# A change to a kernel

A Trainium2 kernel in raw Bass. Each change is traced through the code before it is run; then its result is given, and at the end why.

## The inputs

From the reference program:

~~~python
kernel_name = 'mk_gnn_resnorm_d1_gnn_r8_0c3a28'
_drawn_inputs = setup_inputs
def setup_inputs(seed: int=0):
    np.random.seed(seed)
    _w = jnp.asarray
    def _rec_inputs():
        import jax
        import jax.numpy as jnp
        _gk = jax.random.key(seed)
        x = -0.000202 + 1 * jax.random.normal(jax.random.fold_in(_gk, 1), (12500, 128), jnp.float32)
        src = jax.random.randint(jax.random.fold_in(_gk, 2), (200000,), 0, 12500, jnp.int32)
        dst = jnp.minimum((12500 * jax.random.uniform(jax.random.fold_in(_gk, 3), (200000,)) ** 2.0).astype(jnp.int32), 99999)
        _o = jnp.argsort(dst, stable=True)
        src = src[_o]
        dst = dst[_o]
        edge_attr_128 = 7.68618e-05 + 1.00005 * jax.random.normal(jax.random.fold_in(_gk, 11), (200000, 128), jnp.float32)
        return (x, src, dst, edge_attr_128)
    x, src, dst, edge_attr_128 = _rec_inputs()
    def _L0_gnn_setup():
        import jax, jax.numpy as jnp
        import numpy as np
        HIDDEN = 128
        HEADS = 8
        HEAD_DIM = HIDDEN // HEADS
        N_NODES = 6250
        N_EDGES = 62500
        key = jax.random.key(seed)
        ks = jax.random.split(key, 12)
        s = 1.0 / np.sqrt(HIDDEN)
        inp = {'edge_state': jax.random.normal(ks[0], (N_NODES, HIDDEN), jnp.float32), 'lg_edge_index': jax.random.randint(ks[1], (2, N_EDGES), 0, N_NODES, jnp.int64), 'angle_emb': jax.random.normal(ks[2], (N_EDGES, HIDDEN), jnp.float32), 'Wq': jax.random.normal(ks[3], (HIDDEN, HIDDEN), jnp.float32) * s, 'bq': jnp.zeros((HIDDEN,), jnp.float32), 'Wk': jax.random.normal(ks[4], (HIDDEN, HIDDEN), jnp.float32) * s, 'bk': jnp.zeros((HIDDEN,), jnp.float32), 'Wv': jax.random.normal(ks[5], (HIDDEN, HIDDEN), jnp.float32) * s, 'bv': jnp.zeros((HIDDEN,), jnp.float32), 'We': jax.random.normal(ks[6], (HIDDEN, HIDDEN), jnp.float32) * s, 'Wskip': jax.random.normal(ks[7], (HIDDEN, HIDDEN), jnp.float32) * s, 'bskip': jnp.zeros((HIDDEN,), jnp.float32), 'Wbeta': jax.random.normal(ks[8], (3 * HIDDEN, 1), jnp.float32) * s, 'ln_gamma': jnp.ones((HIDDEN,), jnp.float32), 'ln_beta': jnp.zeros((HIDDEN,), jnp.float32)}
        return inp
    _L0_gnn_all = _L0_gnn_setup()
    _L0_gnn_in = {k: v for k, v in _L0_gnn_all.items() if k in ('Wq', 'bq', 'Wk', 'bk', 'Wv', 'bv', 'We', 'Wskip', 'bskip', 'Wbeta', 'ln_gamma', 'ln_beta')}
    del _L0_gnn_all
    return {'x': x, 'src': src, 'dst': dst, 'edge_attr_128': edge_attr_128, 'L0_gnn_Wq': _L0_gnn_in['Wq'], 'L0_gnn_bq': _L0_gnn_in['bq'], 'L0_gnn_Wk': _L0_gnn_in['Wk'], 'L0_gnn_bk': _L0_gnn_in['bk'], 'L0_gnn_Wv': _L0_gnn_in['Wv'], 'L0_gnn_bv': _L0_gnn_in['bv'], 'L0_gnn_We': _L0_gnn_in['We'], 'L0_gnn_Wskip': _L0_gnn_in['Wskip'], 'L0_gnn_bskip': _L0_gnn_in['bskip'], 'L0_gnn_Wbeta': _L0_gnn_in['Wbeta'], 'L0_gnn_ln_gamma': _L0_gnn_in['ln_gamma'], 'L0_gnn_ln_beta': _L0_gnn_in['ln_beta']}
def setup_inputs(seed=0):
    import zlib
    import numpy as np
    out = dict(_drawn_inputs(seed))
    spreads = {'L0_gnn_bq': (0.0, 0.386),
     'L0_gnn_bk': (0.0, 0.8),
     'L0_gnn_bv': (0.0, 0.1),
     'L0_gnn_bskip': (0.0, 0.1),
     'L0_gnn_ln_gamma': (1.0, 0.2),
     'L0_gnn_ln_beta': (0.0, 0.1)}
    factors = {}
    for name, (base, spread) in spreads.items():
        noise = np.random.default_rng([zlib.crc32(name.encode()), seed]).standard_normal(out[name].shape)
        drawn = base * np.exp(spread * noise) if base else spread * noise
        out[name] = jnp.asarray(drawn.astype(out[name].dtype))
    for name, factor in factors.items():
        out[name] = (out[name] * factor).astype(out[name].dtype)
    return out
~~~

## The kernel

This version passes the check below. Parts that the changes do not touch are left out, as marked.

~~~python
import math
from contextlib import ExitStack
import concourse.bass as bass
from concourse import mybir
F32 = mybir.dt.float32
BF16 = mybir.dt.bfloat16
I32 = mybir.dt.int32
ALU = mybir.AluOpType
ACT = mybir.ActivationFunctionType
AX_X = mybir.AxisListType.X
RMAX = bass.bass_isa.ReduceOp.max
P = 128
H = 8
D = 16
C = H * D
N_NODES = 12500
N_EDGES = 200000
TILES_G = 4
EDGES_G = TILES_G * P
TILES_Q = 2 * TILES_G
PAIRS = 2 * -(-N_EDGES // (4 * EDGES_G))
# ... lines 22 to 27 stand in the diff
AC = C + H
PAIR = TILES_Q * P
FP = PAIRS // 2
FK = GROUPS // FP
# ... lines 32 to 45 left out
UNITS = OUT_BLOCKS // 2
ALL_UNITS = UNITS + 2
# ... lines 48 to 50 left out
STAGES = ("xr", "seen", "gate", "keep", "mix", "inv1", "off1", "unit", "turn", "bend", "lift", "back", "rows", "spread", "inv2",
# ... lines 52 to 55 left out
STEPS = PAIRS + 22
def plan():
    at, ready = {}, []
    p0 = 0
    for u in range(ALL_UNITS):
        if u < UNITS:
            done = PAIRS * math.sqrt(min(1.0, (u + 1) * UW / N_NODES))
# ... lines 63 to 69 stand in the diff
        for stage, delta in zip(STAGES, DELTAS):
            step += delta
            if stage == "out" and step + 2 <= PAIRS:
# ... lines 73 to 79 stand in the diff
    build = dict(zip(free, range(Q_AHEAD, Q_UNITS)))
    for q in range(PAIRS):
        rows = UW * max([Q_AHEAD] + [u + 1 for t, u in build.items() if t + 5 <= q])
        assert rows >= min(N_NODES + P, KEPT * (2 * q + 2) + P)
    return build
def build(nc, xT, x, eaT, srcT, dstT, dst, edgeT, w, out):
    ctx = ExitStack()
    with ctx:
        def sb(name, shape, dt=F32):
            return ctx.enter_context(nc.sbuf_tensor(name, shape, dt))
        def ps(name, shape):
            return ctx.enter_context(nc.psum_tensor(name, shape, F32))
        def sem(name):
            return ctx.enter_context(nc.semaphore(name))
        kv_tab = nc.dram_tensor("kv_tab", (ROWS, 2 * C), F32).ap()
        q_tab = nc.dram_tensor("q_tab", (ROWS, C), F32).ap()
        sum_tab = nc.dram_tensor("sum_tab", (ROWS, AC), F32).ap()
        first_tab = nc.dram_tensor("first_tab", (GROUPS, AC), F32).ap()
# ... lines 98 to 106 left out
        wt = wt_ps[:, 0:2 * TILES_Q * H].rearrange("p (a t h) -> p a t h", a=4, t=TILES_G)
# ... lines 108 to 129 left out
        first = sb("first", [1, GROUPS])
        first_b = sb("first_b", [P, GROUPS])
# ... lines 132 to 134 left out
        flag = sb("flag", [P, 1], I32)
        lows = sb("lows", [P, PAIRS])
# ... lines 137 to 142 stand in the diff
        hot_ne = sb("hot_ne", [P, 4, EDGES_G])
        dist_en = sb("dist_en", [P, 2, TILES_G, P], BF16)
        hot_en = sb("hot_en", [P, 4, TILES_G, P])
        kve = sb("kve", [P, 4, TILES_G, 2, C])
# ... lines 147 to 153 left out
        wv = sb("wv", [P, 4, TILES_G, AC])
        sums = sb("sums", [P, 4, AC])
        ends = sb("ends", [P, 2])
        edge_i = sb("edge_i", [FP, 4, FK], I32)
        edge_f = sb("edge_f", [FP, 4, FK])
        highs = sb("highs", [FP, FK])
        gaps = sb("gaps", [FP, 3, FK])
        unit_end = sb("unit_end", [FP, 1])
        again = sb("again", [FP, FK])
        put_i = sb("put_i", [FP, FK], I32)
        pair_id = sb("pair_id", [FP, PAIRS])
        own = sb("own", [FP, 2, PAIRS])
        own_junk = sb("own_junk", [FP, 2, PAIRS])
        alike = sb("alike", [FP, FK, GROUPS])
        lower = sb("lower", [FP, FK, GROUPS])
        negs = sb("negs", [FP, 2 + FK])
        scales = sb("scales", [FP, 2 + FK])
        firsts = prod[0:FP, :, :].rearrange("p s e -> p (s e)")[:, 0:FK * AC].rearrange("p (k c) -> p k c", k=FK)
        base = kv[0:FP, 0, :, :].rearrange("p t c -> p (t c)")[:, 0:FK * AC].rearrange("p (k c) -> p k c", k=FK)
        g_kve = kve[:, 2, 0, :, :]
        g_kv = kv[:, 0, 0, :]
        g_q = kv[:, 0, 1, 0:C]
# ... lines 176 to 182 left out
        g_own = kve[:, 0, :, :, :].rearrange("p t a c -> p (t a) c")
        g_peers = kve[:, 1, :, :, :].rearrange("p t a c -> p (t a) c")
# ... lines 185 to 209 left out
        u_sum = part(4, 2, AC)
# ... lines 211 to 231 left out
        assert carve[0] <= TILES * H
# ... lines 233 to 235 left out
        spot_x = kv[0:FP, 1, :, :].rearrange("p t c -> p (t c)")[:, 0:FK * C].rearrange("p (k c) -> p k c", k=FK)
        h_sum = wv[:, 0, 0, :]
        h_xt = ea[:, 0, 0:P]
        h_xr = kv[:, 0, 0, 0:CG]
        h_mix = kv[:, 1, 0, 0:C]
        h_bent = kv[:, 2, 0, 0:P]
        h_row = kv[:, 3, 0, 0:C]
        h_junk = kv[:, 0, 1, 0:C]
        h_rz = kv[:, 0, 2, 0:H]
        h_gate = kv[:, 1, 2, 0:8]
        h_bn = kv[:, 2, 2, 0:6]
        h_mv = kv[:, 3, 2, 0:2]
        h_var = kv[:, 3, 3, 0:4]
# ... lines 249 to 273 left out
        wide_ok = sem("wide_ok")
        ea_ld = [sem(f"ea_ld{p}") for p in range(2)]
# ... lines 276 to 281 stand in the diff
        maxb_ok = sem("maxb_ok")
        sum_ok = sem("sum_ok")
# ... lines 284 to 289 left out
        sums_ok = sem("sums_ok")
        kve_ok = sem("kve_ok")
# ... lines 292 to 294 left out
        negp_ok = sem("negp_ok")
        max_ok = sem("max_ok")
# ... lines 297 to 309 stand in the diff
        firsts_ld = sem("firsts_ld")
        firsts_ok = sem("firsts_ok")
# ... lines 312 to 315 left out
        sums_st = sem("sums_st")
        rows_ld = [sem(f"rows_ld{p}") for p in range(2)]
# ... lines 318 to 368 left out
        store_free = sem("store_free")
# ... lines 370 to 372 left out
        kv_rows = kv_tab.rearrange("(r p b) c -> p r (b c)", p=P, b=TB)
        ahead_rows = q_tab[0:Q_AHEAD * UW, :].rearrange("(r p b) c -> p r (b c)", p=P, b=TB)
        sum_rows = sum_tab.rearrange("(b p) c -> p b c", p=P)
# ... lines 376 to 381 left out
        G_OWN, G_EXP, G_WV, G_DVE = 4, 18, 20, 23
        H_DVE, H_ACT, H_PE = 15, 10, 3
# ... lines 384 to 389 stand in the diff
            return P if u < UNITS else FP
        def q_blocks(r):
# ... lines 392 to 395 left out
        def unit_sums(u):
            return u_sum[:, u % 4, :, :] if u < UNITS else base[:, 2 * (u - UNITS):2 * (u - UNITS) + 2, :]
        xr_to = sum_ps[0][:, AC:AC + 2 * CG].rearrange("p (k c) -> p k c", k=2)
        turn_to = sum_ps[1][:, AC:AC + UW].rearrange("p (k c) -> p k c", k=2)
        spot_to = e_ps[0][:, 0:FK * FP].rearrange("p (k c) -> p k c", k=FK)
# ... lines 401 to 405 left out
        def _(sp):
# ... lines 407 to 450 left out
            def window(g):
                return sp.value_load(dst_all[0:1, g * TILES_G:g * TILES_G + 1], min_val=0, max_val=N_NODES)
# ... lines 453 to 456 left out
            def load_row(q):
                if q >= 2:
                    sp.wait_ge(hotne_ok, 2 * q - 2)
                sp.dma_start(row_b[:, q % 2, :], rel_row[:, q * PAIR:(q + 1) * PAIR].to_broadcast([P, PAIR])
                             ).then_inc(row_ld[q % 2], 16)
            def load_queries(q):
# ... lines 463 to 469 stand in the diff
            def store(g):
                w0 = window(g)
                if g:
                    sp.wait_ge(sums_st, 16 * g)
                else:
                    sp.wait_ge(zero_st, 32)
                sp.sem_inc(store_free, 1)
                sp.wait_ge(sums_ok, g + 1)
                sp.dma_start(later_rows[bass.ds(w0, KEPT), :], sums[1:1 + KEPT, g % 4, :]).then_inc(sums_st, 16)
            def store_first(q):
                par = q % 2
                sp.dma_start(first_tab[2 * q:2 * q + 2, :].rearrange("(one u) c -> one u c", one=1),
                             sums[0:1, 2 * par:2 * par + 2, :]).then_inc(rows_st[par], 16)
            def load_firsts():
                for p in range(2):
# ... lines 485 to 491 stand in the diff
                    sp.wait_ge(back_mm, u - 7)
# ... lines 493 to 501 stand in the diff
            load_edges(0)
            sp.wait_ge(rel_st, 16)
# ... lines 504 to 512 left out
            with sp.If(grouped):
                for q in range(2):
                    load_queries(q)
# ... lines 516 to 521 stand in the diff
                    if 4 <= q < PAIRS + 4:
                        store(2 * q - 8)
                    if q - 5 in build:
# ... lines 525 to 528 left out
                        store_queries(build[q - 4])
                    if q > 2 and q + 1 in build:
                        load_nodes(build[q + 1])
# ... lines 532 to 545 stand in the diff
                    sp.wait_ge(rows_out[p], 16 * ((UNITS + 3 - p) // 4))
                sp.wait_ge(spot_out, 16 * FK)
            with sp.Else():
# ... lines 549 to 562 left out
            with sp.If(general):
# ... lines 564 to 567 left out
                def tile_load(t):
                    sp.dma_start(g_ea, eaT[:, bass.ds(t * P, P)]).then_inc(g_ld, 16)
                    sp.dma_start(g_dst, dst_line[:, bass.ds(t * P, P)].to_broadcast([P, P])).then_inc(g_ld, 16)
# ... lines 571 to 578 left out
                with sp.Fori(0, OUT_BLOCKS) as b:
# ... lines 580 to 582 left out
                    sp.sem_inc(store_free, 1)
                    sp.dma_start(out[bass.ds(b * P, P), :], h_row).then_inc(h_st, 16)
                    sp.wait_ge(h_st, 16 * b + 16)
                    sp.sem_inc(store_free, 1)
        @block.gpsimd
        def _(pool):
# ... lines 589 to 602 left out
                pool.wait_ge(tab_st[r], 16 * len(range(r, TAB_ROUNDS, TSLOTS)))
            def gather(q):
# ... lines 605 to 629 stand in the diff
                        in_offset=bass.IndirectOffsetOnAxis(ap=edge_i[:, 0, k:k + 1], axis=0),
                    ).then_inc(base_ld, 16)
            pool.wait_ge(wide_steps, 2)
            pool.partition_all_reduce(spread[:, 2:4], spread[:, 0:2], P, RMAX).then_inc(spread_ok, 1)
            with pool.If(grouped):
                pool.wait_ge(put_ok, 1)
                for p in range(4):
                    pool.wait_ge(rows_out[p], 16 * ((UNITS + 3 - p) // 4))
                for k in range(FK):
                    u = UNITS + k // 2
                    if k % 2 == 0:
                        pool.wait_ge(norm_ok, u + 1)
                    pool.indirect_dma_start(
                        out=out[:, :], out_offset=bass.IndirectOffsetOnAxis(ap=put_i[:, k:k + 1], axis=0),
                        in_=u_row[0:FP, u % 4, k % 2, :], in_offset=None, bounds_check=OUT_BLOCKS * P - 1, oob_is_err=False,
# ... lines 645 to 647 left out
            with pool.If(general):
                def tile_rows(t):
                    pool.sem_inc(g_go, 1)
# ... lines 651 to 653 left out
                    pool.sem_inc(g_go, 1)
                    for k, (to, table, col) in enumerate(((g_kv, kv_tab, 0), (g_q, q_tab, 1), (g_old, sum_tab, 1),
                                                          (g_old_max[:, :], max_tab, 1))):
                        pool.indirect_dma_start(
                            out=to, out_offset=None, in_=table[:, :],
# ... lines 659 to 661 left out
                    pool.sem_inc(g_go, 1)
                    for k, (table, of) in enumerate(((sum_tab, g_new), (max_tab, g_max[:, :]))):
                        pool.indirect_dma_start(
                            out=table[:, :], out_offset=bass.IndirectOffsetOnAxis(ap=g_put[:, :], axis=0),
# ... lines 666 to 678 left out
        def _(pe):
# ... lines 680 to 691 left out
            pe.matmul(max_ps[:, 0:GROUPS], ones_f[:, :], first[:, :], start=True, stop=True).then_inc(first_mm, 1)
# ... lines 693 to 700 left out
            def edge_part(q, par, u, i, first_use):
                g = 2 * q + u
# ... lines 703 to 709 stand in the diff
                                   start=True, stop=True)
                mm.then_inc(e_ok, 1)
            def q_spread(q, par, u, i, first_use):
# ... lines 713 to 718 left out
                for t in range(TILES_G):
                    mm = pe.matmul(q_ps[u][:, t * P:(t + 1) * P], hot_ne[:, 2 * par + u, t * P:(t + 1) * P],
                                   q_win[:, 2 * par + u, :], start=True, stop=True)
                mm.then_inc(q_ok, 1)
# ... lines 723 to 735 left out
            seen = {"xr": 0, "turn": 0, "back": 0, "query": 0}
            def make_queries(r):
                pe.wait_ge(xq_ld[r % 4], 16 * len(range(r, Q_AHEAD - 1, -4)))
                n = q_blocks(r)
                pe.matmul(xr_to[:, 0:n, 0:C], ones_b[:, :], bias3[:, CG:CG + C].unsqueeze(1).to_broadcast([BIAS_K, n, C]),
# ... lines 741 to 746 left out
            def project(u, t):
                m = height(u)
                if u < UNITS:
                    pe.wait_ge(rows_ld[u % 2], 32 * (u // 2 + 1))
                else:
                    pe.wait_ge(spot_ev, u - UNITS + 1)
                pe.wait_ge(sums_ok, min(2 * t - 3, GROUPS))
                if u:
                    pe.wait_ge(xr_ev, u)
                pe.matmul(xr_to[0:m, :, :], ones_b[:, 0:m], bias3[:, 0:CG].unsqueeze(1).to_broadcast([BIAS_K, 2, CG]),
# ... lines 757 to 760 left out
                seen["xr"] = u + 1
            def turn_free(t):
                pe.wait_ge(sums_ok, min(2 * t - 2, GROUPS))
# ... lines 764 to 775 left out
            def turn_back(u, t):
                m = height(u)
# ... lines 778 to 784 stand in the diff
                mm.then_inc(back_mm, 1)
                seen["back"] = u + 1
            def node_sums(q, par, u, first_use=False):
                g = 2 * q + u
                s = 2 * par + u
                if u == 0:
                    if seen["xr"]:
                        pe.wait_ge(xr_ev, seen["xr"])
                    if seen["query"]:
                        pe.wait_ge(qrow_ev, seen["query"])
                    for n in due("xr", q + 1):
                        project(n, q + 1)
                    if q + 1 in build:
                        if q:
                            pe.wait_ge(sums_ok, 2 * q - 1)
                        make_queries(build[q + 1])
                else:
# ... lines 802 to 805 left out
                    for n in due("turn", q + 1):
                        turn(n, q + 1)
                    for n in due("back", q + 1):
# ... lines 809 to 812 left out
                if not first_use:
                    pe.wait_ge(sums_ok, g - 1)
                for t in range(TILES_G):
                    mm = pe.matmul(sum_ps[u][:, 0:AC], hot_en[:, s, t, :], wv[:, s, t, :], start=(t == 0),
                                   stop=(t == TILES_G - 1))
                mm.then_inc(sum_ok, 1)
            def step(q, par, i, sums=True, first_use=False, last=False, top=True, spread=True):
# ... lines 820 to 822 left out
                if not last:
                    for u in range(2):
                        edge_part(q + 1, 1 - par, u, i + par, False)
                if not last:
# ... lines 827 to 832 left out
            with pe.If(grouped):
# ... lines 834 to 849 left out
                for q in range(PAIRS - ROUND, PAIRS):
                    step(q, q % 2, q // 2, last=q == PAIRS - 1, spread=q - LAG + 1 < PAIRS - LAG)
# ... lines 852 to 855 left out
                def fix_sums():
                    pe.wait_ge(mask_ok, 2 * FK + 2)
                    pe.wait_ge(prod_ok, GROUPS)
                    pe.wait_ge(firsts_ok, 2)
                    for k in range(FK):
                        for m in range(FK):
                            mm = pe.matmul(q_ps[k // 2][0:FP, (k % 2) * AC:(k % 2 + 1) * AC], alike[:, m, k:GROUPS:FK],
                                           firsts[:, m, :], start=(m == 0), stop=(m == FK - 1))
# ... lines 864 to 870 stand in the diff
                for t in range(PAIRS + 1, STEPS):
                    for n in due("xr", t):
                        project(n, t)
                    for n in due("turn", t):
                        turn(n, t)
                    for n in due("back", t):
# ... lines 877 to 908 left out
        def _(act):
# ... lines 910 to 915 left out
            def edge_distance(q, u, first_use=False):
# ... lines 917 to 919 left out
                for t in range(TILES_G):
                    last = act.activation(dist_en[:, u, t, :], iota_n[:, :], ACT.Abs,
                                          bias=neg_rel[:, bass.ds(g * TILES_G + t, 1)])
                last.then_inc(disten_ok, 1)
# ... lines 924 to 933 left out
            def weights(q, par, copies, reuse=True):
# ... lines 935 to 938 left out
                act.wait_ge(hotne_ok, min(2 * q + 4, GROUPS))
# ... lines 940 to 946 left out
            def sums_out(q, par, u, i=None):
                g = 2 * q + u
                act.wait_ge(sum_ok, g + 1)
                if i is not None:
                    act.wait_ge(sums_st, 16 * (g - 3))
                    act.wait_ge(rows_st[par], 16 * i)
                act.copy(sums[:, 2 * par + u, :], sum_ps[u][:, 0:AC]).then_inc(sums_ok, 1)
# ... lines 954 to 978 left out
            def gate_exp(u):
# ... lines 980 to 982 left out
                for k in range(2):
                    last = act.activation(u_gate[0:m, 1, u % 8, k:k + 1], u_gate[0:m, 0, u % 8, k:k + 1], ACT.Exp,
                                          scale=-1.0, bias=u_xr[0:m, u % 3, k, C:CG])
                last.then_inc(gexp_ok, 1)
            def keep(u):
                m = height(u)
                act.wait_ge(gate_ready, u + 1)
                for k in range(2):
                    last = act.mul(unit_sums(u)[0:m, k, 0:C], unit_sums(u)[0:m, k, 0:C], u_gate[0:m, 4, u % 8, k:k + 1])
                last.then_inc(keep_ok, 1)
# ... lines 993 to 1001 left out
            def normal(u, which, rows, done):
                m = height(u)
                act.wait_ge(off_ok[which], u + 1)
                for k in range(2):
                    last = act.activation(rows[0:m, k, :], rows[0:m, k, :], ACT.Identity,
                                          bias=u_off[0:m, which, u % 8, k:k + 1], scale=u_inv[0:m, which, u % 8, k:k + 1])
                last.then_inc(done, 1)
# ... lines 1009 to 1030 left out
            def spot_out_of_bank():
                act.wait_ge(spot_mm, 1)
                for v in range(2):
                    u = UNITS + v
                    act.wait_ge(back_mm, u - 7)
                    act.copy(u_xt[:, u % 8, :, 0:FP], spot_to[:, 2 * v:2 * v + 2, :]).then_inc(spot_ev, 1)
            def step(q, par, i, first=None):
# ... lines 1038 to 1048 left out
                if first == 0:
                    act.wait_ge(maxb_ok, 1)
                    act.copy(used_b[:, 0:LAG + 1], neg_ps.to_broadcast([P, LAG + 1])).then_inc(negm_ok, 1)
# ... lines 1052 to 1113 left out
        def _(dve):
# ... lines 1115 to 1117 left out
            dve.tensor_scalar(ident[:, :], iota_pn[:, :], 0.0, None, ALU.is_equal).then_inc(ident_ok, 1)
# ... lines 1119 to 1122 left out
            def table_rows(r):
                if r >= TSLOTS:
                    dve.wait_ge(tab_st[r % TSLOTS], 16 * (r // TSLOTS))
                for b in range(TB):
                    bank = tab_banks[r % 2 * TB + b]
                    dve.wait_ge(tab_mm, r * TB + b + 1)
                    if r < Q_ROUNDS:
                        dve.tensor_tensor(q_ahead[:, r, b, :], bank[:, 2 * C:3 * C], b_kvq[:, 2 * C:3 * C], ALU.add)
                    dve.tensor_tensor(tab_buf[:, r % TSLOTS, b, :], bank[:, 0:2 * C], b_kvq[:, 0:2 * C], ALU.add
# ... lines 1132 to 1135 left out
            dve.tensor_copy(first[:, :], dst_all[0:1, 0:TILES:TILES_G]).then_inc(setup, 1)
# ... lines 1137 to 1142 left out
            dve.tensor_copy(first_b[:, :], max_ps[:, 0:GROUPS]).then_inc(setup, 1)
            dve.wait_ge(setup, 4)
            rows4 = dst_rows_f.rearrange("p (g e) -> p g e", e=EDGES_G)
            dve.tensor_tensor(rel_rows[:, :].rearrange("p (g e) -> p g e", e=EDGES_G), rows4,
                              rows4[:, :, 0:1].to_broadcast([PAIRS // 2, 4, EDGES_G]),
# ... lines 1148 to 1150 left out
            rel3 = neg_rel[:, :].rearrange("p (g t) -> p g t", t=TILES_G)
            dve.tensor_tensor(rel3, first_b[:, :].unsqueeze(2).to_broadcast([P, GROUPS, TILES_G]), rel3,
# ... lines 1153 to 1158 left out
            dve.tensor_copy(edge_f[:, :, :], edge_i[:, :, :]).then_inc(gap_ok, 1)
            dve.wait_ge(iota_ok, 4)
            dve.tensor_scalar(unit_end[:, :], part_id[0:FP, :], float(UW), float(UW - 1), ALU.mult, ALU.add).then_inc(gap_ok, 1)
# ... lines 1162 to 1165 left out
            dve.wait_ge(gap_ok, 2)
            dve.tensor_tensor(gaps[:, 2, :], unit_end[:, :].to_broadcast([FP, FK]), edge_f[:, 3, :], ALU.subtract
                              ).then_inc(gap_ok, 1)
# ... lines 1169 to 1180 stand in the diff
            dve.tensor_reduce(bad[:, 1:2], neg_rel[:, :], AX_X, ALU.min, negate=True).then_inc(low_ok, 1)
            dve.wait_ge(low_ok, 3)
            dve.tensor_scalar(bad[:, 1:2], bad[:, 1:2], float(-KEPT), None, ALU.add).then_inc(setup, 1)
# ... lines 1184 to 1189 left out
            dve.tensor_tensor(w_out[:, :], wbeta[:, 0, :], wbeta[:, 2, :], ALU.add).then_inc(gate_ok, 1)
            dve.tensor_tensor(w_skip[:, :], wbeta[:, 2, :], wbeta[:, 1, :], ALU.subtract).then_inc(gate_ok, 1)
            dve.wait_ge(gate_ok, 2)
            dve.tensor_tensor_reduce(skip_junk[:, :], wskip[:, 0:C], w_skip[:, :], 1.0, 0.0, ALU.mult, ALU.add,
# ... lines 1194 to 1197 left out
            dve.tensor_tensor_reduce(skip_junk[0:BIAS_K, :], bskip[0:BIAS_K, :], w_skip[0:BIAS_K, :], 1.0, 0.0, ALU.mult,
                                     ALU.add, bias_row[:, C:CG]).then_inc(wskip_ok, 1)
# ... lines 1200 to 1211 left out
            for k in range(1, BIAS_K):
                dve.wait_ge(bias_ok, 4 + k)
                dve.scalar_tensor_tensor(bias3[:, :], bias_part[:, k, :], ident[0:BIAS_K, k:k + 1], bias3[:, :], ALU.mult,
                                         ALU.add).then_inc(bias_ok, 1)
            dve.wait_ge(bad_ok, 1)
            dve.tensor_scalar(flag[:, :], bad_all[:, :], 0.0, None, ALU.is_le).then_inc(flag_ok, 1)
            dve.wait_ge(flag_ok, 1)
            grouped = dve.value_load(flag[0:1, 0:1], min_val=0, max_val=1)
# ... lines 1220 to 1237 stand in the diff
                                  q_ps[u][:, :].rearrange("p (t c) -> p t c", c=C),
                                  kve[:, s, :, 0, :], ALU.mult).then_inc(prod_ok, 1)
            def logits(q, par, u):
# ... lines 1241 to 1244 left out
                dve.tensor_reduce(ring[:, q % ROUND, u * (TILES_G * H):(u + 1) * (TILES_G * H)],
                                  prod[:, u, :].rearrange("p (h d) -> p h d", d=D), AX_X, ALU.add).then_inc(logit_ok, 1)
# ... lines 1247 to 1263 left out
            def weighted(q, par, u, reuse):
# ... lines 1265 to 1269 left out
                dve.tensor_tensor(wv[:, s, :, 0:C].rearrange("p t (h d) -> p t h d", d=D),
                                  kve[:, s, :, 1, :].rearrange("p t (h d) -> p t h d", d=D),
                                  wt[:, s, :, :].unsqueeze(3).to_broadcast([P, TILES_G, H, D]),
                                  ALU.mult).then_inc(wv_ok, 1)
            def node_one_hot(q, par, u, i, reuse=True):
# ... lines 1275 to 1277 left out
                if reuse:
                    dve.wait_ge(q_ok, g - 3)
                dve.tensor_tensor(hot_ne[:, 2 * par + u, :], row_b[:, par, u * EDGES_G:(u + 1) * EDGES_G],
                                  row_id.to_broadcast([P, EDGES_G]), ALU.is_equal).then_inc(hotne_ok, 1)
            def attention(u):
                m = height(u)
                rows = unit_sums(u)
                if u < UNITS:
                    dve.wait_ge(rows_ld[u % 2], 32 * (u // 2 + 1))
                else:
                    dve.wait_ge(fix_ok, FK)
# ... lines 1289 to 1298 left out
                for k in range(2):
                    last = dve.tensor_tensor_reduce(u_junk[0:m, k, :], rows[0:m, k, 0:C], w_out[0:m, :], 1.0, 0.0, ALU.mult,
                                                    ALU.add, u_gate[0:m, 0, u % 8, k:k + 1])
                last.then_inc(score_ok, 1)
            def gate(u):
                m = height(u)
                dve.wait_ge(gexp_ok, u + 1)
                dve.tensor_scalar(u_gate[0:m, 2, u % 8, :], u_gate[0:m, 1, u % 8, :], 1.0, None, ALU.add).then_inc(gden_ok, 1)
# ... lines 1307 to 1311 left out
            def statistics(u, which, rows):
                m = height(u)
                s = 2 * (u % 8)
                for k in range(2):
                    last = dve.bn_stats(u_bn[0:m, which, s + k, :], rows[0:m, k, :])
                last.then_inc(bn_ok[which], 1)
                dve.wait_ge(bn_ok[which], u + 1)
                for k in range(2):
                    last = dve.bn_aggr(u_mv[0:m, which, s + k, :], u_bn[0:m, which, s + k, :])
                last.then_inc(mv_ok[which], 1)
# ... lines 1322 to 1327 left out
            def mix(u):
# ... lines 1329 to 1332 left out
                for k in range(2):
                    last = dve.scalar_tensor_tensor(u_mix[0:m, u % 3, k, :], u_xr[0:m, u % 3, k, 0:C],
                                                    u_gate[0:m, 3, u % 8, k:k + 1], unit_sums(u)[0:m, k, 0:C],
                                                    ALU.mult, ALU.add)
                last.then_inc(mix_ok, 1)
                dve.wait_ge(mix_ok, u + 1)
                statistics(u, 0, u_mix[:, u % 3, :, :])
            def lift(u):
                m = height(u)
                dve.wait_ge(bend_ok, u + 1)
                dve.scalar_tensor_tensor(u_bent[:, u % 3, :, 0:m], u_xt[:, u % 8, :, 0:m], 2.0, u_bent[:, u % 3, :, 0:m],
                                         ALU.mult, ALU.add).then_inc(lift_ok, 1)
# ... lines 1345 to 1347 left out
            def unit_part(t):
# ... lines 1349 to 1360 left out
                for u in due("mix", t):
# ... lines 1362 to 1381 left out
            with dve.If(grouped):
                dve.tensor_copy(row_id, part_id[:, :]).then_inc(rowid_ok, 1)
                dve.wait_ge(rowid_ok, 1)
                for k in range(FK):
                    dve.tensor_scalar(alike[:, k, :], first_b[0:FP, :], edge_f[:, 0, k:k + 1], None, ALU.is_equal
                                      ).then_inc(mask_ok, 1)
                    dve.tensor_scalar(lower[:, k, :], first_b[0:FP, :], edge_f[:, 0, k:k + 1], BIG, ALU.is_ge,
                                      ALU.mult).then_inc(mask_ok, 1)
                for c in range(2):
                    dve.tensor_scalar(own[:, c, :], pair_id[:, :], float(c), None, ALU.is_equal).then_inc(mask_ok, 1)
# ... lines 1392 to 1403 left out
                def own_scales():
                    dve.wait_ge(mask_ok, 2 * FK + 2)
# ... lines 1406 to 1416 stand in the diff
                def scale_firsts():
                    dve.wait_ge(scales_ok, 1)
# ... lines 1419 to 1424 left out
                def fix_base():
                    dve.wait_ge(base_ld, 16 * FK)
                    for k in range(FK):
                        dve.wait_ge(fix_mm, k + 1 if k % 2 else k + 2)
                        dve.scalar_tensor_tensor(base[:, k, :], base[:, k, :], scales[:, 2 + k:3 + k],
                                                 q_ps[k // 2][0:FP, (k % 2) * AC:(k % 2 + 1) * AC], ALU.mult, ALU.add
                                                 ).then_inc(fix_ok, 1)
                for t in range(PAIRS, STEPS):
# ... lines 1433 to 1442 left out
            dve.tensor_tensor(spread[:, 0:1], spread[:, 2:3], spread[:, 3:4], ALU.add).then_inc(wide_steps, 1)
            dve.wait_ge(wide_steps, 3)
            dve.tensor_scalar(wide[:, :], spread[:, 0:1], RANGE, 0.0, ALU.is_le, ALU.is_equal).then_inc(wide_ok, 1)
            dve.wait_ge(wide_ok, 1)
            general = dve.value_load(wide[0:1, 0:1], min_val=0, max_val=1)
            def general_tile(t):
# ... lines 1449 to 1457 left out
                link(dve.tensor_tensor(g_kve, g_kv.rearrange("p (a c) -> p a c", a=2),
                                       e_ps[0][:, 0:C].unsqueeze(1).to_broadcast([P, 2, C]), ALU.add))
                link(dve.tensor_tensor(g_prod, g_kve[:, 0, :], g_q, ALU.mult))
                link(dve.tensor_reduce(g_logit[:, :], g_prod.rearrange("p (h d) -> p h d", d=D), AX_X, ALU.add))
# ... lines 1462 to 1494 left out
            with dve.If(general):
# ... lines 1496 to 1498 left out
                with dve.Fori(0, OUT_BLOCKS) as b:
# ... lines 1500 to 1506 left out
                    tied(dve.tensor_tensor(by_head, by_head, h_rz.unsqueeze(2).to_broadcast([P, H, D]), ALU.mult), 3)
                    tied(dve.tensor_tensor_reduce(h_junk, h_sum[:, 0:C], w_out[:, :], 1.0, 0.0, ALU.mult, ALU.add,
                                                  h_gate[:, 0:1]), 4)
                    dve.wait_ge(h_act, H_ACT * b + 2)
                    tied(dve.tensor_scalar(h_gate[:, 2:3], h_gate[:, 1:2], 1.0, None, ALU.add), 5)
                    tied(dve.reciprocal(h_gate[:, 3:4], h_gate[:, 2:3]), 6)
                    tied(dve.tensor_scalar(h_gate[:, 4:5], h_gate[:, 3:4], -1.0, 1.0, ALU.mult, ALU.add), 7)
                    dve.wait_ge(h_act, H_ACT * b + 3)
                    tied(dve.scalar_tensor_tensor(h_mix, h_xr[:, 0:C], h_gate[:, 3:4], h_sum[:, 0:C], ALU.mult, ALU.add), 8)
                    tied(dve.bn_stats(h_bn, h_mix), 9)
                    dve.sem_inc(stats_in, 1)
# ... lines 1518 to 1521 left out
                    tied(dve.scalar_tensor_tensor(h_bent, h_xt, 2.0, h_bent, ALU.mult, ALU.add), 12)
                    dve.wait_ge(h_pe, H_PE * b + 3)
                    tied(dve.bn_stats(h_bn, e_ps[0][:, 0:C]), 13)
                    dve.sem_inc(stats_in, 1)
# ... lines 1526 to 1529 left out
def kernel(**inputs):
# ... lines 1531 to 1536 left out
    ea[:, :N_EDGES] = np.asarray(inputs["edge_attr_128"]).T
    src = np.zeros(EDGES, np.int32)
    src[:N_EDGES] = inputs["src"]
    dst = np.full(EDGES, N_NODES, np.int32)
    dst[:N_EDGES] = inputs["dst"]
# ... lines 1542 to 1548 stand in the diff
        "x": x, "xT": np.ascontiguousarray(x.T), "eaT": ea,
        "srcT": np.ascontiguousarray(src.reshape(TILES, P).T),
        "dstT": np.ascontiguousarray(dst.reshape(TILES, P).T),
        "dst": dst, "edgeT": np.ascontiguousarray(edges.reshape(4, FP, FK).transpose(1, 0, 2)),
# ... lines 1553 to 1564 left out
~~~

## The check

Each version is built for the chip and then run in the instruction-level simulator with its race detector on. The run must end, and the outputs must be finite and agree with the reference within bounds. A version can fail by a data race, a semaphore race, a deadlock, NaN or inf, wrong values, a read of memory that it has not written, or a refusal by the build. The simulator fills memory that was never written with NaN and refuses most reads of bytes that still belong to an earlier tile.

## Change 1, to the kernel above

~~~diff
--- before.py
+++ after.py
@@ -22,6 +22,8 @@
 GROUPS = 2 * PAIRS
 TILES = GROUPS * TILES_G
 EDGES = TILES * P
+REAL_TILES = -(-N_EDGES // P)
+REAL_GROUPS = -(-REAL_TILES // TILES_G)
 BLOCKS = 99
 ROWS = BLOCKS * P
 OUT_BLOCKS = 98
@@ -63,7 +65,7 @@
             p0 = max(p0 + 1, math.ceil(done + 5.2))
             if p0 < PAIRS + 4:
                 p0 += p0 % 2
-            ready.append(min(GROUPS, 2 * p0 - 8))
+            ready.append(min(REAL_GROUPS, 2 * p0 - 8))
         else:
             p0 += 1
         step = p0
@@ -73,7 +75,7 @@
                 step += 2
             at.setdefault(stage, {}).setdefault(step, []).append(u)
     last = max(max(steps) for steps in at.values())
-    assert last < STEPS and max(ready) == GROUPS
+    assert last < STEPS and max(ready) == REAL_GROUPS == GROUPS - 1
     return at, ready
 def query_plan():
     free = [t for t in range(1, PAIRS) if t not in plan()[0]["xr"]]
@@ -137,6 +139,7 @@
         spread = sb("spread", [P, 4])
         wide = sb("wide", [P, 1], I32)
         kv = sb("kv", [P, 4, TILES_G, 2 * C])
+        kv_spare = sb("kv_spare", [P, 2 * C])
         ea = sb("ea", [P, 2, 2 * EDGES_G])
         row_b = sb("row_b", [P, 2, 2 * EDGES_G], BF16)
         q_win = sb("q_win", [P, 4, C])
@@ -276,6 +279,7 @@
         row_ld = [sem(f"row_ld{p}") for p in range(2)]
         qw_ld = [sem(f"qw_ld{p}") for p in range(2)]
         kv_ld = [sem(f"kv_ld{s}") for s in range(4)]
+        head_ld = [sem(f"head_ld{k}") for k in range(3)]
         e_ok = sem("e_ok")
         q_ok = sem("q_ok")
         topT_ok = sem("topT_ok")
@@ -297,13 +301,10 @@
         hoten_ok = sem("hoten_ok")
         wv_ok = sem("wv_ok")
         rows_st = [sem(f"rows_st{p}") for p in range(2)]
-        load_free = sem("load_free")
         edge_ld = sem("edge_ld")
         gap_ok = sem("gap_ok")
-        again_ok = sem("again_ok")
         put_ok = sem("put_ok")
         mask_ok = sem("mask_ok")
-        lower_ok = sem("lower_ok")
         end_ok = sem("end_ok")
         negs_ok = sem("negs_ok")
         scales_ok = sem("scales_ok")
@@ -384,6 +385,14 @@
         at, ready = plan()
         build = query_plan()
         SPOT_STEP = [t for t, us in at["xr"].items() if UNITS in us][0]
+        def kve_head(q):
+            return 3 * q + 1
+        def head_rows(q):
+            return kv_spare[:, :] if q % 3 == 2 else kv[:, 2 * (q % 3), 0, :]
+        def kve_count(g):
+            return 3 * (g // 2) + 2 + g % 2
+        def real_tiles(g):
+            return max(0, min(TILES_G, REAL_TILES - g * TILES_G))
         def due(stage, t):
             return at[stage].get(t, [])
         def height(u):
@@ -463,7 +472,7 @@
                 nodes = [window(2 * q + u) for u in range(2)]
                 if q >= 2:
                     sp.wait_ge(q_ok, 2 * q - 2)
-                    sp.sem_inc(load_free, 1)
+                    sp.sem_inc(store_free, 1)
                 for u in range(2):
                     sp.dma_start(q_win[:, 2 * (q % 2) + u, :], q_tab[bass.ds(nodes[u], P), :]
                                  ).then_inc(qw_ld[q % 2], 16)
@@ -485,7 +494,6 @@
                     sp.wait_ge(rows_st[p], 16 * (PAIRS // 2))
                 sp.dma_start(firsts[:, :, :], first_tab.rearrange("(p k) c -> p k c", k=FK)).then_inc(firsts_ld, 16)
             def load_unit(u):
-                sp.wait_ge(sums_st, 16 * ready[u])
                 if u >= 4:
                     sp.wait_ge(mix_ok, u - 3)
                 if u >= 8:
@@ -493,9 +501,10 @@
                 if u >= 2:
                     sp.wait_ge(att_ok, u - 1)
                     sp.wait_ge(xr_mm, u - 1)
-                sp.dma_start(u_sum[:, u % 4, :, :], sum_rows[:, 2 * u:2 * u + 2, :]).then_inc(rows_ld[u % 2], 16)
                 sp.dma_start(u_xt[:, u % 8, :, :], xT[:, u * UW:(u + 1) * UW].rearrange("p (k c) -> p k c", k=2)
                              ).then_inc(rows_ld[u % 2], 16)
+                sp.wait_ge(sums_st, 16 * ready[u])
+                sp.dma_start(u_sum[:, u % 4, :, :], sum_rows[:, 2 * u:2 * u + 2, :]).then_inc(rows_ld[u % 2], 16)
             def store_unit(u):
                 sp.wait_ge(norm_ok, u + 1)
                 sp.dma_start(out_rows[:, 2 * u:2 * u + 2, :], u_row[:, u % 4, :, :]).then_inc(rows_out[u % 4], 16)
@@ -516,6 +525,8 @@
                 for r in range(Q_AHEAD, Q_AHEAD + 3):
                     load_nodes(r)
                 load_row(2)
+                held = []
+                last_loads = {PAIRS + 4: [u for u in range(UNITS) if ready[u] == REAL_GROUPS]}
                 for q in range(2, STEPS):
                     if q < PAIRS:
                         load_edges(q)
@@ -532,14 +543,20 @@
                     if q + 1 < PAIRS:
                         load_row(q + 1)
                     if 4 <= q < PAIRS + 4:
-                        store(2 * q - 7)
+                        if 2 * q - 7 < REAL_GROUPS:
+                            store(2 * q - 7)
                         store_first(q - 4)
                     if q == PAIRS + 4:
                         load_firsts()
-                    for u in due("xr", q):
-                        if u < UNITS:
-                            load_unit(u)
-                    for u in due("out", q):
+                    for u in due("xr", q) if q < PAIRS + 4 else last_loads.pop(q, []):
+                        load_unit(u)
+                    late = due("out", q)
+                    if PAIRS < q < PAIRS + 4:
+                        held.extend(late)
+                        late = []
+                    elif q == PAIRS + 4:
+                        late = held + late
+                    for u in late:
                         if u < UNITS:
                             store_unit(u)
                 for p in range(4):
@@ -605,25 +622,31 @@
                 par = q % 2
                 for u in range(2):
                     s = 2 * par + u
-                    if q >= 2:
-                        pool.wait_ge(kve_ok, 2 * q + u - 3)
                     for t in range(TILES_G):
+                        if q >= 2 and u == 0 and t == 0:
+                            pool.wait_ge(q_ok, 2 * (q - 2) + 2)
+                            if q >= 3:
+                                pool.wait_ge(kve_ok, kve_head(q - 3))
+                        elif q >= 2 and t == 1 - u:
+                            pool.wait_ge(kve_ok, kve_count(2 * q + u - 4))
                         tile = (2 * q + u) * TILES_G + t
+                        if tile >= REAL_TILES:
+                            continue
                         pool.indirect_dma_start(
-                            out=kv[:, s, t, :], out_offset=None, in_=kv_tab[:, :],
+                            out=head_rows(q) if u == t == 0 else kv[:, s, t, :], out_offset=None, in_=kv_tab[:, :],
                             in_offset=bass.IndirectOffsetOnAxis(ap=src_all[:, tile:tile + 1], axis=0),
-                        ).then_inc(kv_ld[s], 16)
+                        ).then_inc(head_ld[q % 3] if u == t == 0 else kv_ld[s], 16)
             with pool.If(grouped):
                 pool.wait_ge(ix_ld, 16)
                 for q in range(PAIRS):
                     gather(q)
-                pool.wait_ge(kve_ok, GROUPS - 2)
+                pool.wait_ge(kve_ok, kve_count(GROUPS - 3))
                 for k in range(FK):
                     pool.indirect_dma_start(
                         out=spot_x[:, k, :], out_offset=None, in_=x[:, :],
                         in_offset=bass.IndirectOffsetOnAxis(ap=edge_i[:, 0, k:k + 1], axis=0),
                     ).then_inc(spot_ld, 16)
-                pool.wait_ge(sums_st, 16 * GROUPS)
+                pool.wait_ge(sums_st, 16 * REAL_GROUPS)
                 for k in range(FK):
                     pool.indirect_dma_start(
                         out=base[:, k, :], out_offset=None, in_=sum_tab[:, :],
@@ -703,7 +726,7 @@
                 if u == 0:
                     pe.wait_ge(ea_ld[par], 16 * (i + 1))
                 if not first_use:
-                    pe.wait_ge(kve_ok, g - 1)
+                    pe.wait_ge(kve_ok, kve_count(g - 2))
                 for t in range(TILES_G):
                     mm = pe.matmul(e_ps[u][:, t * P:(t + 1) * P],
                                    ea[:, par, (u * TILES_G + t) * P:(u * TILES_G + t + 1) * P], we[:, :],
@@ -778,7 +801,7 @@
                 pe.wait_ge(lift_ok, u + 1)
                 turn_free(t)
                 if back_step[u] >= PAIRS + 2:
-                    pe.wait_ge(kve_ok, GROUPS)
+                    pe.wait_ge(kve_ok, kve_count(GROUPS - 1))
                 to = back_to(u)
                 for k in range(2):
                     mm = pe.transpose(to[0:m, k, :], u_bent[:, u % 3, k, 0:m], ident[:, :])
@@ -864,7 +887,7 @@
                         mm.then_inc(fix_mm, 1)
                 def spot_turn():
                     pe.wait_ge(spot_ld, 16 * FK)
-                    pe.wait_ge(kve_ok, GROUPS)
+                    pe.wait_ge(kve_ok, kve_count(GROUPS - 1))
                     for k in range(FK):
                         mm = pe.transpose(spot_to[:, k, :], spot_x[:, k, :], ident[0:FP, 0:FP])
                     mm.then_inc(spot_mm, 1)
@@ -1169,12 +1192,12 @@
             dve.tensor_tensor(gaps[:, 0, :], highs[:, :], edge_f[:, 1, :], ALU.subtract).then_inc(gap_ok, 1)
             dve.scalar_tensor_tensor(gaps[:, 1, :], edge_f[:, 0, :], float(-KEPT), edge_f[:, 2, :], ALU.add, ALU.subtract
                                      ).then_inc(gap_ok, 1)
-            dve.tensor_tensor(again[:, :], edge_f[:, 2, :], edge_f[:, 0, :], ALU.is_equal).then_inc(again_ok, 1)
+            dve.tensor_tensor(again[:, :], edge_f[:, 2, :], edge_f[:, 0, :], ALU.is_equal).then_inc(gap_ok, 1)
             table_rows(12)
             table_rows(13)
             dve.wait_ge(gap_ok, 5)
             dve.tensor_reduce(bad[0:FP, 2:3], gaps[:, :, :].rearrange("p a k -> p (a k)"), AX_X, ALU.max).then_inc(low_ok, 1)
-            dve.wait_ge(again_ok, 1)
+            dve.wait_ge(gap_ok, 6)
             dve.scalar_tensor_tensor(put_i[:, :], again[:, :], float(ROWS), edge_f[:, 0, :], ALU.mult, ALU.add
                                      ).then_inc(put_ok, 1)
             table_rows(14)
@@ -1220,18 +1243,28 @@
             def keys_values(q, par, u, i, reuse):
                 g = 2 * q + u
                 s = 2 * par + u
-                dve.wait_ge(kv_ld[s], 16 * TILES_G * (i + 1))
+                if u:
+                    dve.wait_ge(kv_ld[s], 16 * (TILES_G * i + real_tiles(g)))
+                else:
+                    dve.wait_ge(head_ld[q % 3], 16 * (q // 3 + 1))
                 dve.wait_ge(e_ok, g + 1)
                 if reuse:
                     dve.wait_ge(wv_ok, g - 3)
                 e4 = e_ps[u][:, :].rearrange("p (t c) -> p t c", c=C).unsqueeze(2)
-                dve.tensor_tensor(kve[:, s, :, :, :], kv[:, s, :, :].rearrange("p t (a c) -> p t a c", a=2),
-                                  e4.to_broadcast([P, TILES_G, 2, C]), ALU.add).then_inc(kve_ok, 1)
+                if u == 0:
+                    dve.tensor_tensor(kve[:, s, 0, :, :], head_rows(q).rearrange("p (a c) -> p a c", a=2),
+                                      e4[:, 0, :, :].to_broadcast([P, 2, C]), ALU.add).then_inc(kve_ok, 1)
+                a = 1 - u
+                if u == 0:
+                    dve.wait_ge(kv_ld[s], 16 * ((TILES_G - 1) * i + real_tiles(g) - 1))
+                dve.tensor_tensor(kve[:, s, a:TILES_G, :, :],
+                                  kv[:, s, a:TILES_G, :].rearrange("p t (a c) -> p t a c", a=2),
+                                  e4[:, a:TILES_G, :, :].to_broadcast([P, TILES_G - a, 2, C]), ALU.add).then_inc(kve_ok, 1)
             def products(q, par, u, first_use):
                 g = 2 * q + u
                 s = 2 * par + u
                 dve.wait_ge(q_ok, g + 1)
-                dve.wait_ge(kve_ok, g + 1)
+                dve.wait_ge(kve_ok, kve_count(g))
                 if not (first_use and par == 0):
                     dve.wait_ge(logit_ok, g - 1)
                 dve.tensor_tensor(prod[:, u, :].rearrange("p (t c) -> p t c", c=C),
@@ -1406,11 +1439,11 @@
                     dve.wait_ge(negm_ok, PAIRS - LAG)
                     by_pair = lower[:, :, :].rearrange("p k (j u) -> p k j u", u=2)
                     dve.tensor_tensor(by_pair, by_pair, used_b[0:FP, :].unsqueeze(1).unsqueeze(3).to_broadcast(
-                        [FP, FK, PAIRS, 2]), ALU.add).then_inc(lower_ok, 1)
+                        [FP, FK, PAIRS, 2]), ALU.add).then_inc(mask_ok, 1)
                     for c in range(2):
                         dve.tensor_tensor_reduce(own_junk[:, c, :], own[:, c, :], used_b[0:FP, :], 1.0, 0.0, ALU.mult,
                                                  ALU.add, negs[:, c:c + 1]).then_inc(negs_ok, 1)
-                    dve.wait_ge(lower_ok, 1)
+                    dve.wait_ge(mask_ok, 2 * FK + 3)
                     dve.tensor_reduce(negs[:, 2:2 + FK], lower[:, :, :], AX_X, ALU.min).then_inc(negs_ok, 1)
                     dve.wait_ge(lows_ok, PAIRS)
                     dve.tensor_reduce(spread[:, 1:2], lows[:, :], AX_X, ALU.max).then_inc(wide_steps, 1)
@@ -1542,7 +1575,7 @@
     first = dst[::EDGES_G]
     stored = np.full(GROUPS, 2 * ROWS, np.int32)
     for u, groups in enumerate(plan()[1]):
-        if groups < GROUPS:
+        if groups < REAL_GROUPS:
             stored[u * FK] = first[groups]
     edges = np.stack([first, np.append(first[1:], 2 * ROWS), np.append(-1, first[:-1]), stored]).astype(np.int32)
     arrays = {
~~~

### Trace

1. The hunks in order.
   - Constants: `REAL_TILES`, `REAL_GROUPS`.
   - `plan`: `ready` is capped at `REAL_GROUPS`, with a new assert.
   - SBUF: `kv_spare`, [128, 256] fp32, 1024 bytes per partition.
   - Semaphores: three `head_ld` added; `load_free`, `again_ok`, `lower_ok` removed.
   - Helpers: `kve_head`, `head_rows`, `kve_count`, `real_tiles`.
   - `load_queries`: increments `store_free`.
   - `load_unit`: `u_xt` goes first, then the `sums_st` wait and `u_sum`.
   - SP loop: the last group store is dropped, late unit loads move to one step, some output stores are held.
   - Pool `gather`: new waits, head rows in three buffers, padding tiles skipped; the later Pool waits are recounted.
   - PE: `kve_ok` waits recounted.
   - DVE: `again` counts on `gap_ok`, the `lower` add on `mask_ok`; `keys_values` is split; `products` waits on `kve_count`.
   - Host: `stored` uses `REAL_GROUPS`.

2. Constants. `PAIRS` = 2·ceil(200000/2048) = 196, `GROUPS` = 392, `REAL_TILES` = 1563, `REAL_GROUPS` = 391. The assert `REAL_GROUPS == GROUPS - 1` holds. Group 390 has tiles 1560..1563, so `real_tiles(390)` = 3; `real_tiles(391)` = 0.

3. Does `kve_count` match the increments? Pair q issues head, rest of u=0, then all of u=1: counts 3q+1, 3q+2, 3q+3. `kve_count(g)` gives 3q+2 for u=0 and 3q+3 for u=1. Group 0 gives 2, group 389 gives 585, group 391 gives 588, the total. `kve_head(q)` = 3q+1. These agree. PE's `kve_ok` wait for g-2 covers both reads of `e_ps[u]` before it is rewritten. Other `kve_ok` waits may stand in lines left out; they cannot be checked.

4. Head buffers. `head_rows(q)` gives `kv[:,0,0]` for q%3=0, `kv[:,2,0]` for 1 and `kv_spare` for 2. Remaining u=0 tiles use t=1..3 of slots 0 and 2; u=1 uses slots 1 and 3 whole. No overlap. Is a head overwritten early? The head of q=3 goes to `kv[:,0,0]` and waits for `kve_head(0)` = 1, DVE's completed read of head 0. Head 2 goes to the unused `kv_spare`, so only `q_ok` is waited on. At q=100 the wait is 292 = 3·97+1, the head of pair 97 in the same buffer. At t=1, u=0 the wait is `kve_count(2q-4)`, the previous user of the slot; at t=0, u=1 it is `kve_count(2q-3)`. Closed by those lines.

5. Can the new `q_ok` wait hang Pool? Gather q wants 2q-2, the query spread of pair q-2. That needs `q_win`, `hot_ne` and products of earlier pairs, whose gathers are already issued. For q=2 it needs 2, for q=195 it needs 388. None needs gather q.

6. Load counts. `head_ld[q % 3]` wants 16(q//3+1): q=0 gives 16, q=3 gives 32, q=195 gives 1056, with one DMA per use. The next DMA on that semaphore is issued only after `kve_head(q)`, hence after the wait. `kv_ld` for u=0 has three DMAs per use: q=0 gives 48, q=194 (i=97) gives 16·294, and q=195 gives 16·(291+2), with exactly two issued. For u=1, q=195 wants 16·388, reached at q=193. The Trainium skill's DMA page warns that two transfers in flight on one semaphore can fill each other's count; here each wait equals the total issued, and the following batch waits for the consumer. No wait can be met by a foreign increment.

7. What do the skipped tiles read? At q=195, `kv[:,2,3]` and all of `kv[:,3]` hold pair 193's gathered rows. They are written and finite, and the `kv_ld` values cover their completion. These edges have `dst` = 12500, so they enter only row 12500, outside the real nodes. `eaT` behind them has printed values only up to `N_EDGES`; its fill is unchanged. The maximum for pair 195 may shift through ordinary finite logits, which cancels in normalization.

8. Dropped store of group 391. Its window starts at row 12500 and would write 12501 onward. Are those rows needed? They are padding. Unit 48 reads rows 12288..12543. Group 390 starts near node 12460 (320 real edges at about 8 per node) and writes `KEPT` rows after it; the table is also preceded by `zero_st`, whose extent is left out. `first_tab` still gets the group's first row from `store_first`. `base` row 12500 is in group 390's window. Real rows are unaffected.

9. `sums_st` totals. Even groups 0..390 come from q=4..199, odd ones 1..389: 391 stores. Waits for `16 * REAL_GROUPS` are met exactly; ACT wants at most 16·388. No printed wait wants 392.

10. Late loads. By `plan`, unit 46 has p0=198, unit 47 has 199.53→200, unit 48 has 202, then 203 and 204 for the two spot units. `ready` is 391 only for 47 and 48, so step 200 loads `[47, 48]`. Removing `u < UNITS` is safe, since the spot units lie past 200. The `DELTAS` are left out, but an xr delta of 0 or 1 keeps each unit loaded once.
    Does loading 48 early hang? It wants `mix_ok` 45, `back_mm` 41, `att_ok` 47 and `xr_mm` 47, that is mix(44), back(40), attention(46), project(46). Their inputs were loaded by step 198 and group 390 was stored at 199. No needed event comes from a later SP instruction, save possibly a held output store.

11. Held stores. Outputs due at 197..199 wait until after those loads. All steps fit under 218, so for the held units, whose out lies past `PAIRS` and gets no `step += 2`, out is at most 13 after p0; the held units are likely among 39 to 41. Their `u_row` slots are wanted by units 43 to 45, with p0 of 192 and more, at the late `rows` stage. Mix(44) starts from p0=194, and `rows` follows eight or more stages after mix. A cycle would need rows(43) to precede mix(44) or attention(46); the stage order makes this unlikely, though exact deltas are left out. Order per `rows_out` semaphore and totals are unchanged.

12. `load_unit` order. Of the waits, `u_xt` moves ahead only of `sums_st`; its reuse waits still precede it. Consumers want 32 per unit, both DMAs, and the next unit of that parity waits for `att_ok` and `xr_mm`. `u_sum` still follows `sums_st`.

13. Merged semaphores. Printed `gap_ok` increments are copy, `unit_end`, gaps 2, 0, 1: five, then `again` as the sixth. The wait for 5 still covers the gaps and the wait for 6 covers `again`, all from DVE, whose queue is strict FIFO by the Trainium skill's PSUM page. `mask_ok` has 2·4+2 = 10, the `lower` add makes 11, and the wait is 2·FK+3 = 11. PE's wait for 10 still covers `alike`. `store_free` has no printed waiter, and only SP increments it.

14. Operands. The head add writes [P,2,C] from SBUF [P,2,C] and a broadcast PSUM [P,1,C]: one PSUM input, matching shapes. The rest is [P,3,2,C] or [P,4,2,C]. `q % 3` needs Python integers; PE's `q + 1 in build` shows unrolled steps. Semaphore count is unchanged. SBUF grows 1 KiB; the total cannot be formed.

15. Weighing. No certain fault was met. The riskiest new access is the head gather into a buffer read three pairs earlier, closed by `pool.wait_ge(kve_ok, kve_head(q - 3))`. Residual risk is the held stores with unseen deltas (a hang), an unseen `kve_ok` wait, and SBUF space. The forecast is a pass.

Verdict before the run: it passes the check (chance of passing: 82 in 100).

### Result

The version failed with a data race.

~~~text
RaceCondition: Single-core race (core 0)
READ(sums) without proper synchronization with prior op WRITE(sums) which is Activation instruction #3627, but this READ is only synchronized with Activation instructions through #3626. The current op is SDMA packets on HWDGE queue of SP (qSPDynamicHW) engines 0 (#1681 on engine 0).
Prior Instruction I-40651 : ACT TensorCopy wait:S[rows_st1]>=1552 out=[dt.float32@sums_set+408:[[544, 128], [1, 136]]] in=[dt.float32@sum_ps1_set:[[512, 128], [1, 136]]]  update:S[sums_ok]++1
Current Instruction I-15079 :  SP DMACopy out=[dt.float32@first_tab_set+53040:[[272, 1], [1, 272]]] in=[dt.float32@sums_set+272:[[544, 1], [1, 272]]] queue=qSPDynamicHW mode=Copy oob_is_err=True cce_op=AluOpType.bypass single_packet=False ant_dge_precooked=True  update:S[rows_st1]+=16
~~~

## Trying a fix

The write is ACT's `act.copy` in `sums_out`: offset 408 = 3·136 is slot 3, and `rows_st1` at 1552 = 16·97 makes it pair 195, group 391. The read is the DMA of `store_first(195)`: `first_tab` offset 53040 = 390·136, `sums` offset 272, so slots 2 and 3. `store_first` has no wait of its own; it relied on `store(391)`, which waited for `sums_ok` 392. The new `if 2 * q - 7 < REAL_GROUPS:` skips that store and its wait. At q = 199 only `store(390)`'s wait for 391 remains. A repair must supply 392 before this read, without the padding store. An `else` branch does so where the wait was lost. `load_firsts` regains, through `rows_st`, its order after group 391's sums. Every other printed `store_first` follows its pair's odd store.

~~~diff
--- before.py
+++ after.py
@@ -546,4 +546,6 @@
                         if 2 * q - 7 < REAL_GROUPS:
                             store(2 * q - 7)
+                        else:
+                            sp.wait_ge(sums_ok, GROUPS)
                         store_first(q - 4)
                     if q == PAIRS + 4:
~~~

At q = 199 SP waits for all 392 `sums_ok` increments, so both slots are written before `store_first(195)` reads them. The wait stands where `store(391)` made it before, so the order towards ACT returns; no DMA, semaphore total or byte is added. The `sums_st` total stays 391 stores. What remains is what the early stop may have hidden: the held output stores with unseen deltas, or a left-out wait on a renumbered semaphore. A pass is likely. Chance of passing: 85 in 100.

The patched version passed the check.

The run confirms that the race is gone and that no second fault reaches the check; the patched version was not run on a chip. The patch cures the fault: the last pair's read again follows ACT's last copy, at the point where SP waited before the change. The padding store stays dropped, so no part of the change is given up. A wait for `2 * q + 2` on `sums_ok` at the top of `store_first` would order this read as well.

## Why change 1 failed

The rule that decides the case is in the Trainium skill's architecture overview: engines run in parallel and synchronize only through semaphores. Before the change the odd store, called just ahead of `store_first`, protected the read with its own wait, although that wait served another DMA.

A chip has the same unordered read, and `first_tab` row 391 could hold group 387's row (not run). Group 391 starts at padding node 12500, so harm to the real outputs looks unlikely, but lines left out prevent settling it.

The trace in hindsight. Step 8 went wrong. It covered the dropped store and stated "`first_tab` still gets the group's first row from `store_first`", which assumed that the row was ready in `sums`. It asked only which DRAM rows the store wrote, never which waits went with it.

Step 9 counted the 391 stores correctly but looked only at `sums_st`; the same list of stores showed that SP no longer waits for the last `sums_ok` count. Step 15 then said that no certain fault was met, and the patched version passes with that one wait put back.

The counts in steps 3, 6 and 10 hold on recount.

To carry over. When a guard skips a call that contains a semaphore wait, check each later access that relied on it, on that queue or behind a signal from it, above all a helper with no wait of its own, from the trip where the skip happens.
